# Token tower with two attention layers and a gated mixture of experts

A Trainium2 kernel in raw Bass, and a series of changes to it. Each change is traced through the code, then its result is given.

The kernel carries 2 sequences of 2048 rows in `h_all` as 16 chunks of 128 rows per sequence. A first loop over chunks runs causal attention with mean and variance normalised scores; a second loop, `a2`, normalises again and fills the fp16 high and low parts `qhh`, `ql`, `khl` and `v16`. A third loop runs causal softmax attention in blocks of 512 queries, with a row maximum taken first, and then the gate and the expert biases; a last loop applies the 8 experts. Each of the tensor, vector, scalar, Pool and sync engines has its own instruction stream, and the eight PSUM banks in `ps` are handed between the tensor, vector and scalar engines. Counting semaphores give the order, some of them started with a credit by vector memsets into `credit`.

## The inputs

The reference program's inputs, by name, type and shape:

~~~text
x: int32 [2, 2048]
L0_tok_W: float32 [128, 50257]
L0_tok_b: float32 [128]
L0_attn_w_qkv: float32 [128, 384]
L0_attn_w_out: float32 [128, 128]
L0_attn_b_out: float32 [128]
L0_attn_norm_g: float32 [1, 8, 1, 1]
L0_attn_norm_b: float32 [1, 8, 1, 1]
L0_ffn_ln_g: float32 [128]
L0_ffn_ln_b: float32 [128]
L0_ffn_Wq: float32 [128, 128]
L0_ffn_Wk: float32 [128, 128]
L0_ffn_Wv: float32 [128, 128]
L0_ffn_Wo: float32 [128, 128]
L0_ffn_qn_g: float32 [64]
L0_ffn_kn_g: float32 [64]
L0_ffn_gate_W: float32 [128, 8]
L0_ffn_gate_b: float32 [8]
L0_ffn_W1: float32 [8, 128, 512]
L0_ffn_b1: float32 [8, 512]
L0_ffn_W2: float32 [8, 512, 128]
L0_ffn_b2: float32 [8, 128]
~~~

## The kernel

This version passes the check below. Parts that the changes do not touch are left out, as marked.

~~~python
from contextlib import ExitStack
import numpy as np
import concourse.bass as bass
from concourse import mybir
F32 = mybir.dt.float32
F16 = mybir.dt.float16
I32 = mybir.dt.int32
ALU = mybir.AluOpType
ACT = mybir.ActivationFunctionType
AX = mybir.AxisListType.X
P = 128
B, N, D = 2, 2048, 128
NT = N // P
T = B * NT
HA, DA = 8, 16
HS, DS = 2, 64
E, FF = 8, 512
FT = FF // P
NQ = N // 512
CH = 512
LN_EPS = 1e-5
DOT_EPS = 1e-8 * D
L2_EPS = 1e-12
NEG = -60000.0
WS = 64.0
VW = 2 * DS + 1
C_ID, C_U, C_L, C_LAST, C_BLK, C_HEAD, C_INV, C_POS = 0, 128, 256, 384, 512, 640, 648, 664
C_END = C_POS + NT * D
R_TB, R_BO, R_GB, R_NG, R_NB = 0, 128, 256, 264, 272
R_END = 280
K_LG, K_LB, K_QG, K_KG, K_B1 = 0, 1, 2, 3, 4
K_END = K_B1 + E * FT
def tower(nc, ids, emb_rows, consts, consts16, rows, cols, w_qkv, w_out, w_sm, w_o, w_gate, w1, w2, b2, out):
    with ExitStack() as ctx:
        def sb(name, shape, dt=F32):
            return ctx.enter_context(nc.sbuf_tensor(name, shape, dt))
        def sem(name):
            return ctx.enter_context(nc.semaphore(name))
# ... lines 39 to 53 left out
        ln_eps, l2_eps = eps[:, 0:2], eps[:, 2:10]
        credit = sb("credit", [P, 16])
        h_all = sb("h_all", [P, T, D])
        khl = sb("khl", [P, HS, B * N], F16)
# ... lines 58 to 79 left out
        def early(*dims):
            n = int(np.prod(dims))
            piece = arena[:, taken[0]:taken[0] + n]
            taken[0] += n
            assert taken[0] <= 2 * E * FF
            names_ = "abcd"[:len(dims)]
            return piece if len(dims) == 1 else piece.rearrange(
                f"p ({' '.join(names_)}) -> p {' '.join(names_)}", **dict(zip(names_[1:], dims[1:])))
# ... lines 88 to 115 left out
        qkn = sb("qkn", [P, B, 4, 2, DS])
        mx = sb("mx", [P, 4, NQ])
        mpad = sb("mpad", [P, HS, 4, DS + 1], F16)
        p32 = sb("p32", [P, 2, CH])
# ... lines 120 to 132 left out
        hlo = blkf[:, 3 * CH:4 * CH].bitcast(F16).rearrange("p (u t) -> p u t", u=2)
        gs = sb("gs", [P, B * NQ, 4, E])
        ps = ctx.enter_context(nc.psum_tensor("ps", [P, 8, 512], F32))
        names = """load_c load_w load_s load_stage split_done gathered0 gathered setup
            stats veps rstd hb_ready xn_ready xnT_ps xnT_sb x0_link xsT_sb qkT_ps qkT_sb qkv_ps qkv_sb
            blk_ready dt_ps dt_sb sq_ready state_ps sg_ready x_ps cum_sb var_ready r_ready gr_ready grmu_ready
            coef ao_ready aoT_ps aoT_sb pr_ps h1_ready attn0 attnT0_ps attnT0_sb front_link core_link direct_link
            pos_ready stats2 st2_link rr_link rr_ready x2_ready x2T_ps hxT_sb qkv2_ps sqqk ss_ready rn_link rn_ready
            qkn_ready vhi_ready vlo_ready qkd_ps hi_ready lo_ready kh1_ready
            sm_ps sm_used max_link mneg mrow_ps mrow_sb s_ps p_ready plo_ready pv_done o_link o_used och_ready
            oT_ps oT_sb y_ps yhi_ready ylo_ready lg_ps lg_link lg_ready eg_ready gate_ready gT_ps gT_sb b2_ps h2_ready
            split_link hid_ps hid_ready hhi_ready hlo_ready w2_done eo_used stored"""
        S = {name: sem(name) for name in names.split()}
        NPIECE = (E * FF) // 1024
        CR = 2
        NEXP = B * NQ * E
# ... lines 149 to 151 left out
        def _(sp):
# ... lines 153 to 162 left out
            sp.dma_start(b2s[:], b2).then_inc(S["load_s"], 16)
            sp.wait_ge(S["h1_ready"], NT)
            for n in range(2 * NPIECE):
                if n >= 1:
                    sp.wait_ge(S["split_done"], n)
                src = (w1 if n < NPIECE else w2)[:, (n % NPIECE) * 1024:(n % NPIECE) * 1024 + 1024]
                sp.dma_start(stage, src).then_inc(S["load_stage"], 16)
            for c in range(NQ):
                with sp.Fori(0, B) as b:
                    sp.wait_ge(S["eo_used"], (2 * c + b + 1) * E * 4 + 8)
                    for r in range(4):
                        sp.dma_start(out[ds(b * N + c * CH + r * P, P), :],
                                     h_all[:, ds(8 * c + 2 * r + b, 1), :].rearrange("p a d -> p (a d)")
                                     ).then_inc(S["stored"], 16)
            sp.wait_ge(S["stored"], 16 * 4 * B * NQ)
        @block.gpsimd
        def _(pool):
# ... lines 180 to 193 left out
            def front(c, par, first=False):
# ... lines 195 to 198 left out
                if not first:
                    pool.wait_ge(S["h1_ready"], c - 1)
                g.tensor_tensor(hb[par], h_all[:, ds(2 * c, 2), :],
                                row[:, R_BO:R_BO + D].unsqueeze(1).to_broadcast([P, B, D]),
                                ALU.add).then_inc(S["hb_ready"], 1)
            def shifted(c, par):
                pool.wait_ge(S["xnT_sb"], c + 1)
                g.tensor_tensor(xsT[par], xnT[par], x0[:].unsqueeze(2).to_broadcast([P, B, P]), ALU.subtract
                                ).then_inc(S["xsT_sb"], 1)
            def q_blocks(c, par, first=False):
                pool.wait_ge(S["qkT_sb"], c + 1)
                for b in range(B):
                    if not first:
                        pool.wait_ge(S["dt_ps"], 2 * c + b - 1)
                    g.tensor_tensor(blkbuf[:, b],
                                    qkT[par][:, 1 if first else 0, b, :].unsqueeze(1).to_broadcast([P, HA, P]),
                                    head.unsqueeze(2).to_broadcast([P, HA, P]), ALU.mult
                                    ).then_inc(S["blk_ready"], 1)
# ... lines 217 to 261 left out
            def l2_factors(c):
                pool.wait_ge(S["ss_ready"], c + 1)
                g.tensor_tensor(ss[:, 1], ss[:, 0], l2_eps, ALU.add).then_inc(S["rn_link"], 1)
                pool.wait_ge(S["rn_link"], 2 * c + 2)
                g.tensor_tensor(ss[:, 2], ss[:, 1], mhalf[:, 0:8], ALU.pow).then_inc(S["rn_ready"], 1)
            def keys_high(c, par):
                for b in range(B):
                    pool.wait_ge(S["hi_ready"], 2 * c + b + 1)
                    g.tensor_copy(kh1[0:DS, :, ds(b * N + c * P, P)],
                                  khl[0:DS, :, ds(b * N + c * P, P)]).then_inc(S["kh1_ready"], 1)
# ... lines 272 to 295 left out
        def _(act):
            a = nc.scalar
            def front(c, par):
                act.wait_ge(S["xnT_ps"], c + 1)
                a.copy(xnT[par].rearrange("p b t -> p (b t)"), ps[:, 0, 0:B * P]).then_inc(S["xnT_sb"], 1)
                act.wait_ge(S["qkT_ps"], c + 1)
                a.copy(qkT[par].rearrange("p a b t -> p (a b t)"), ps[:, 1, :]).then_inc(S["qkT_sb"], 1)
            def cum_out(c):
                act.wait_ge(S["x_ps"], 2 * c + 2)
                a.copy(cum[:].rearrange("p b a d -> p b (a d)"), ps[:, 5:7, 0:2 * D]).then_inc(S["cum_sb"], 1)
            def ao_out(c):
                act.wait_ge(S["aoT_ps"], c + 1)
                a.copy(aoT.rearrange("p b t -> p (b t)"), ps[:, 0, B * P:]).then_inc(S["aoT_sb"], 1)
            front(0, 0)
            for b in range(B):
                act.wait_ge(S["attnT0_ps"], b + 1)
                a.copy(dtm[:, b].rearrange("p (z h) j -> p z (h j)", z=2), ps[:, 3:5, :]).then_inc(S["attnT0_sb"], 1)
            cum_out(0)
            ao_out(0)
            front(1, 1)
            def core(c, par, nxt):
                if nxt:
                    act.wait_ge(S["xnT_ps"], c + 2)
                    a.copy(xnT[par].rearrange("p b t -> p (b t)"), ps[:, 0, 0:B * P]).then_inc(S["xnT_sb"], 1)
                for b in range(B):
                    act.wait_ge(S["dt_sb"], 2 * c + b + 1)
                    a.activation(sq[:, b], dtm[:, b], ACT.Square).then_inc(S["sq_ready"], 1)
                if nxt:
                    act.wait_ge(S["qkT_ps"], c + 2)
                    a.copy(qkT[par].rearrange("p a b t -> p (a b t)"), ps[:, 1, :]).then_inc(S["qkT_sb"], 1)
                cum_out(c)
                ao_out(c)
            with act.Fori(1, NT - 2, 2) as c:
                for u in range(2):
                    core(c + u, u, True)
            core(NT - 1, 0, False)
            def a2(c, par):
                act.wait_ge(S["x2T_ps"], c + 1)
                a.activation(hxT[par][:].rearrange("p b t -> p (b t)"), ps[:, 0, B * P * par:B * P * (par + 1)],
                             ACT.Identity, bias=col[:, K_LB:K_LB + 1], scale=col[:, K_LG:K_LG + 1]
                             ).then_inc(S["hxT_sb"], 1)
                act.wait_ge(S["qkv2_ps"], c + 1)
                a.activation(qk2[:], ps[:, 1:3, 0:2 * D], ACT.Square).then_inc(S["sqqk"], 1)
                a.copy(v16[:, ds(2 * c, B), :, 0:DS],
                       ps[:, 1:3, 2 * D:3 * D].rearrange("p b (h d) -> p b h d", h=HS)).then_inc(S["vhi_ready"], 1)
                for b in range(B):
                    act.wait_ge(S["qkd_ps"], 2 * c + b + 1)
                    at = ds(b * N + c * P, P)
                    a.activation(qhh[:, :, at], ps[:, 3 + b, 0:2 * P].rearrange("p (h t) -> p h t", h=HS),
                                 ACT.Copy, scale=qkg8[:])
                    a.activation(khl[:, :, at], ps[:, 3 + b, 2 * P:4 * P].rearrange("p (h t) -> p h t", h=HS),
                                 ACT.Copy, scale=col[:, K_KG:K_KG + 1]).then_inc(S["hi_ready"], 1)
            with act.Fori(0, NT - 1, 2) as c:
                for u in range(2):
                    a2(c + u, u)
            def probs(s0, u, lo=0):
                act.wait_ge(S["s_ps"], s0 + 1)
                act.wait_ge(S["plo_ready"], s0 + 1)
                act.wait_ge(S["pv_done"], s0 + 1)
                a.activation(p32[:, u, lo:], ps[:, u, lo:], ACT.Exp)
                a.activation(phi[:, u, lo:], ps[:, u, lo:], ACT.Exp).then_inc(S["p_ready"], 1)
            base = 0
            for c in range(NQ):
                steps = 4 * c + 4
                with act.Fori(0, B) as b:
                    for h in range(HS):
                        it = 4 * c + 2 * b + h
                        act.wait_ge(S["mrow_ps"], it + 1)
                        a.copy(ql[DS:DS + 1, h, ds(b * N + c * CH, CH)], ps[DS:DS + 1, 4, :]).then_inc(S["mrow_sb"], 1)
                        s0 = base + (2 * b + h) * steps
                        for d in range(4):
                            probs(s0 + d, d % 2, d * P)
                        if c:
                            with act.Fori(0, c) as kb:
                                for i in range(4):
                                    probs(s0 + 4 + 4 * kb + i, i % 2)
                    m = 2 * c + b
                    act.wait_ge(S["oT_ps"], m + 1)
                    a.copy(oT, ps[:, 4, :]).then_inc(S["oT_sb"], 1)
                    act.wait_ge(S["y_ps"], m + 1)
                    a.copy(y32, ps[:, 5, :])
                    a.copy(yhi[:, ds(m * CH, CH)], ps[:, 5, :]).then_inc(S["yhi_ready"], 1)
                    act.wait_ge(S["lg_ready"], m + 1)
                    a.activation(gt[:, 1], gt[:, 0], ACT.Exp).then_inc(S["eg_ready"], 1)
                    act.wait_ge(S["gT_ps"], m + 1)
                    a.copy(gT[:], ps[0:E, 4, :]).then_inc(S["gT_sb"], 1)
                base += 4 * steps
            with act.Fori(0, NEXP) as n:
                for f in range(FT):
                    s = n * FT + f
                    act.wait_ge(S["hid_ps"], s + 1)
                    act.wait_ge(S["hlo_ready"], s + 1)
                    a.activation(hid[:, f % 2], ps[:, f % 2, :], ACT.Gelu_apprx_tanh,
                                 bias=col[:, ds(K_B1 + (n % E) * FT + f, 1)], scale=1.0 / WS
                                 ).then_inc(S["hid_ready"], 1)
        @block.vector
        def _(dve):
            v = nc.vector
            for i, name in enumerate(["sm_used", "p_ready", "plo_ready", "pv_done", "hid_ready", "hlo_ready", "w2_done"]):
                v.memset(credit[:, i:i + 1], 0.0).then_inc(S[name], CR)
            v.memset(credit[:, 15:16], 0.0).then_inc(S["eo_used"], 8)
            v.memset(kh1[DS:DS + 1, :, :], 1.0).then_inc(S["pos_ready"], 1)
            dve.wait_ge(S["load_w"], 80)
            v.tensor_scalar(qkg8[:], col[:, K_QG:K_QG + 1], float(DS) ** 0.5, None, ALU.mult).then_inc(S["pos_ready"], 1)
            v.tensor_tensor(pos, pos, row[:, R_TB:R_TB + D].unsqueeze(1).to_broadcast([P, NT, D]),
                            ALU.add).then_inc(S["pos_ready"], 1)
            dve.wait_ge(S["pos_ready"], 3)
            def embed(c, par):
                h = h_all[:, ds(2 * c, 2), :]
                v.tensor_tensor(h, h, cst[:, ds(C_POS + c * D, D)].unsqueeze(1).to_broadcast([P, B, D]),
                                ALU.add).then_inc(S["front_link"], 1)
                dve.wait_ge(S["front_link"], 2 * c + 1)
                v.memset(credit[:, 13:14], 0.0)
                for b in range(B):
                    last = v.bn_stats(st6[:, b], h_all[:, ds(2 * c + b, 1), :].rearrange("p a d -> p (a d)"))
                last.then_inc(S["front_link"], 1)
                dve.wait_ge(S["front_link"], 2 * c + 2)
                v.memset(credit[:, 13:14], 0.0)
                for b in range(B):
                    last = v.bn_aggr(mv[par][:, b], st6[:, b])
                last.then_inc(S["stats"], 1)
            def normed(c, par):
                dve.wait_ge(S["rstd"], c + 1)
                dve.wait_ge(S["stats"], c + 1)
                for b in range(B):
                    last = v.tensor_scalar(xn[par][:, b], h_all[:, ds(2 * c + b, 1), :].rearrange("p a d -> p (a d)"),
                                           mv[par][:, b, 0:1], rs[par][:, b:b + 1], ALU.subtract, ALU.mult)
                last.then_inc(S["xn_ready"], 1)
            def rows_out(c, par):
                for b in range(B):
                    dve.wait_ge(S["qkv_ps"], 2 * c + b + 1)
                    v.tensor_copy(qkv[par][:, b], ps[:, 2, 0:3 * D].rearrange("p (a d) -> p a d", d=D)
                                  ).then_inc(S["qkv_sb"], 1)
            def state_out(c):
                dve.wait_ge(S["state_ps"], 2 * c + B)
                for b in range(B):
                    v.tensor_tensor(sg[:, b], ps[:, 7, b * 2 * D:(b + 1) * 2 * D].rearrange("p (a d) -> p a d", d=D),
                                    blk.unsqueeze(1).to_broadcast([P, 2, D]), ALU.mult).then_inc(S["sg_ready"], 1)
            def h1_out(c, par):
                dve.wait_ge(S["pr_ps"], c + 1)
                dve.wait_ge(S["hb_ready"], c + 1)
                v.tensor_tensor(h_all[:, ds(2 * c, 2), :], ps[:, 0, B * P:].rearrange("p (b d) -> p b d", b=B),
                                hb[par], ALU.add).then_inc(S["h1_ready"], 1)
            dve.wait_ge(S["gathered0"], 16 * B)
            embed(0, 0)
# ... lines 441 to 449 left out
            def link(ins):
                nonlocal links
                links += 1
                ins.then_inc(S["direct_link"], 1)
                dve.wait_ge(S["direct_link"], links)
# ... lines 455 to 483 left out
            def core(c, par, nxt):
                if nxt:
                    embed(c + 1, par)
                for b in range(B):
                    if nxt and b == 1:
                        normed(c + 1, par)
                    dve.wait_ge(S["dt_ps"], 2 * c + b + 1)
                    dve.wait_ge(S["x_ps"], 2 * c + b - 1)
                    v.tensor_tensor(dtm[:, b], ps[:, 3:5, :].rearrange("p z (h j) -> p (z h) j", j=P),
                                    upper.unsqueeze(1).to_broadcast([P, HA, P]), ALU.mult).then_inc(S["dt_sb"], 1)
                state_out(c)
                q = qkv[1 - par][:, :, 0, :]
                k = 6 * (c - 1)
                dve.wait_ge(S["x_ps"], 2 * c + 2)
                dve.wait_ge(S["cum_sb"], c + 1)
                v.tensor_tensor(prod, ps[:, 5:7, :].rearrange("p b (a z d) -> p b a z d", z=2, d=D)[:, :, :, 0, :],
                                q.unsqueeze(2).to_broadcast([P, B, 2, D]), ALU.mult).then_inc(S["core_link"], 1)
                dve.wait_ge(S["core_link"], k + 1)
                v.tensor_reduce(ab[:].rearrange("p b a h -> p (b a h)"),
                                prod.rearrange("p b a (h e) -> p (b a h) e", e=DA), AX, ALU.add
                                ).then_inc(S["core_link"], 1)
                dve.wait_ge(S["core_link"], k + 2)
                inv = cst[:, ds(C_INV + c, 1)]
                v.tensor_scalar(sm[:, 0], ab[:, :, 0], inv, None, ALU.mult).then_inc(S["core_link"], 1)
                v.tensor_tensor(sm[:, 1], ps[:, 2, 3 * D:3 * D + 16].rearrange("p (b h) -> p b h", b=B), ab[:, :, 1],
                                ALU.add)
                dve.wait_ge(S["core_link"], k + 3)
                v.tensor_tensor(sm[:, 2], sm[:, 0], sm[:, 0], ALU.mult).then_inc(S["core_link"], 1)
                dve.wait_ge(S["core_link"], k + 4)
                v.scalar_tensor_tensor(sm[:, 4], sm[:, 1], inv, sm[:, 2], ALU.mult, ALU.subtract
                                       ).then_inc(S["core_link"], 1)
                dve.wait_ge(S["core_link"], k + 5)
                v.tensor_scalar(sm[:, 3], sm[:, 4], 0.0, DOT_EPS, ALU.max, ALU.add).then_inc(S["var_ready"], 1)
                if nxt:
                    rows_out(c + 1, par)
                dve.wait_ge(S["coef"], c + 1)
                v.tensor_tensor(ao.rearrange("p b (h e) -> p b h e", e=DA),
                                ps[:, 5:7, 3 * D:4 * D].rearrange("p b (h e) -> p b h e", e=DA),
                                sm[:, 5].unsqueeze(3).to_broadcast([P, B, HA, DA]), ALU.mult)
                v.tensor_tensor(ao2.rearrange("p b (h e) -> p b h e", e=DA),
                                ps[:, 5:7, D:2 * D].rearrange("p b (h e) -> p b h e", e=DA),
                                sm[:, 7].unsqueeze(3).to_broadcast([P, B, HA, DA]), ALU.mult
                                ).then_inc(S["core_link"], 1)
                dve.wait_ge(S["core_link"], k + 6)
                v.tensor_tensor(ao, ao, ao2, ALU.add).then_inc(S["ao_ready"], 1)
                h1_out(c, 1 - par)
            with dve.Fori(1, NT - 2, 2) as c:
                for u in range(2):
                    core(c + u, u, True)
            core(NT - 1, 0, False)
            def a2(c, par):
                dve.wait_ge(S["h1_ready"], c + 1)
                v.memset(credit[:, 13:14], 0.0)
                for b in range(B):
                    last = v.bn_stats(st2[:, b], h_all[:, ds(2 * c + b, 1), :].rearrange("p a d -> p (a d)"))
                last.then_inc(S["st2_link"], 1)
                dve.wait_ge(S["st2_link"], c + 1)
                v.memset(credit[:, 13:14], 0.0)
                for b in range(B):
                    last = v.bn_aggr(mv2[par][:, b], st2[:, b])
                last.then_inc(S["stats2"], 1)
                dve.wait_ge(S["stats2"], c + 1)
                dve.wait_ge(S["rr_ready"], c + 1)
                for b in range(B):
                    last = v.tensor_scalar(x2[par][:, b], h_all[:, ds(2 * c + b, 1), :].rearrange("p a d -> p (a d)"),
                                           mv2[par][:, b, 0:1], rr[par][:, 3, b:b + 1], ALU.subtract, ALU.mult)
                last.then_inc(S["x2_ready"], 1)
                dve.wait_ge(S["sqqk"], c + 1)
                v.tensor_reduce(ss[:, 0], qk2[:].rearrange("p b (g e) -> p (b g) e", e=DS), AX, ALU.add
                                ).then_inc(S["ss_ready"], 1)
                dve.wait_ge(S["vhi_ready"], c + 1)
                v.tensor_tensor(v16[:, ds(2 * c, B), :, DS + 1:],
                                ps[:, 1:3, 2 * D:3 * D].rearrange("p b (h e) -> p b h e", h=HS),
                                v16[:, ds(2 * c, B), :, 0:DS], ALU.subtract).then_inc(S["vlo_ready"], 1)
                dve.wait_ge(S["rn_ready"], c + 1)
                for b in range(B):
                    v.tensor_tensor(qkn[:, b], ps[:, 1 + b, 0:2 * D].rearrange("p (g e) -> p g e", e=DS)
                                    .unsqueeze(2).to_broadcast([P, 4, 2, DS]),
                                    ss[:, 2, 4 * b:4 * b + 4].unsqueeze(2).unsqueeze(3).to_broadcast([P, 4, 2, DS]),
                                    ALU.mult).then_inc(S["qkn_ready"], 1)
                for b in range(B):
                    at = ds(b * N + c * P, P)
                    dve.wait_ge(S["hi_ready"], 2 * c + b + 1)
                    v.scalar_tensor_tensor(ql[0:DS, :, at], ps[0:DS, 3 + b, 0:2 * P].rearrange("p (h t) -> p h t", h=HS),
                                           qkg8[0:DS], qhh[0:DS, :, at], ALU.mult, ALU.subtract)
                    v.scalar_tensor_tensor(khl[DS:, :, at], ps[DS:, 3 + b, 2 * P:].rearrange("p (h t) -> p h t", h=HS),
                                           col[DS:, K_KG:K_KG + 1], khl[DS:, :, at], ALU.mult, ALU.subtract
                                           ).then_inc(S["lo_ready"], 1)
            with dve.Fori(0, NT - 1, 2) as c:
                for u in range(2):
                    a2(c + u, u)
            def low_parts(s, u, lo=0):
                dve.wait_ge(S["p_ready"], s + 1 + CR)
                dve.wait_ge(S["pv_done"], s + 1)
                v.tensor_tensor(plo[:, u, lo:], p32[:, u, lo:], phi[:, u, lo:], ALU.subtract
                                ).then_inc(S["plo_ready"], 1)
            base, mbase = 0, 0
            for c in range(NQ):
                steps = 4 * c + 4
                with dve.Fori(0, B) as b:
# ... lines 584 to 594 left out
                        v.tensor_reduce(rl[:], mx[:, :, 0:c + 1], AX, ALU.max).then_inc(S["max_link"], 1)
                        dve.wait_ge(S["max_link"], it0 + h + 1)
                        v.tensor_scalar(mpad[:, h, :, DS], rl[:], -1.0, None, ALU.mult).then_inc(S["mneg"], 1)
                    for h in range(HS):
                        s0 = base + (2 * b + h) * steps
                        for d in range(4):
                            low_parts(s0 + d, d % 2, d * P)
                        if c:
                            with dve.Fori(0, c) as kb:
                                for i in range(4):
                                    low_parts(s0 + 4 + 4 * kb + i, i % 2)
                        it = it0 + h
                        dve.wait_ge(S["pv_done"], s0 + steps + CR)
                        if h == 0:
                            dve.wait_ge(S["oT_ps"], m)
                        o = ps[:, 6:8, 0:2 * VW].rearrange("p a (z e) -> p a z e", e=VW)
                        rlv = rl[:].rearrange("p (a z) -> p a z", a=2)
                        v.reciprocal(rlv, o[:, :, :, DS]).then_inc(S["o_link"], 1)
                        dve.wait_ge(S["o_link"], 2 * it + 1)
                        rlb = rlv.unsqueeze(3).to_broadcast([P, 2, 2, DS])
                        v.tensor_tensor(ot[:, 0].rearrange("p (a z) e -> p a z e", a=2), o[:, :, :, DS + 1:], rlb, ALU.mult)
                        v.tensor_tensor(ot[:, 1].rearrange("p (a z) e -> p a z e", a=2), o[:, :, :, 0:DS], rlb,
                                        ALU.mult).then_inc(S["o_used"], 1)
                        dve.wait_ge(S["o_used"], it + 1)
                        v.tensor_tensor(och[:, :, h * DS:(h + 1) * DS], ot[:, 0], ot[:, 1], ALU.add
                                        ).then_inc(S["och_ready"], 1)
                        v.memset(credit[:, 14:15], 0.0).then_inc(S["o_link"], 1)
                    dve.wait_ge(S["yhi_ready"], m + 1)
                    v.tensor_tensor(ylo[:, ds(m * CH, CH)], ps[:, 5, :], yhi[:, ds(m * CH, CH)], ALU.subtract
                                    ).then_inc(S["ylo_ready"], 1)
                    dve.wait_ge(S["lg_ps"], m + 1)
                    v.tensor_tensor(gt[:, 2], ps[:, 4, 0:4 * E].rearrange("p (r e) -> p r e", e=E),
                                    row[:, R_GB:R_GB + E].unsqueeze(1).to_broadcast([P, 4, E]), ALU.add
                                    ).then_inc(S["lg_link"], 1)
                    dve.wait_ge(S["lg_link"], 5 * m + 1)
                    v.tensor_reduce(gl[:, 0], gt[:, 2], AX, ALU.max).then_inc(S["lg_link"], 1)
                    dve.wait_ge(S["lg_link"], 5 * m + 2)
                    v.tensor_tensor(gt[:, 0], gt[:, 2], gl[:, 0].unsqueeze(2).to_broadcast([P, 4, E]), ALU.subtract
# ... lines 633 to 635 left out
                    dve.wait_ge(S["lg_link"], 5 * m + 3)
                    v.reciprocal(gl[:, 2], gl[:, 1]).then_inc(S["lg_link"], 1)
                    dve.wait_ge(S["lg_link"], 5 * m + 4)
                    v.tensor_tensor(gt[:, 3], gt[:, 1], gl[:, 2].unsqueeze(2).to_broadcast([P, 4, E]), ALU.mult
                                    ).then_inc(S["gate_ready"], 1)
                    dve.wait_ge(S["gate_ready"], m + 1)
                    v.tensor_scalar(gs[:, ds(m, 1)].rearrange("p a r e -> p (a r) e"), gt[:, 3], 1.0 / WS, None, ALU.mult
                                    ).then_inc(S["lg_link"], 1)
                    dve.wait_ge(S["b2_ps"], m + 1)
                    hc = h_all[:, ds(8 * c + b, 4, step=2), :]
                    v.tensor_tensor(hc, ps[:, 5, :].rearrange("p (r d) -> p r d", r=4), hc, ALU.add
                                    ).then_inc(S["h2_ready"], 1)
                base += 4 * steps
                mbase += 4 * steps
            dve.wait_ge(S["h2_ready"], B * NQ)
            dve.wait_ge(S["lg_link"], 5 * B * NQ)
            def high_parts(n, f):
                s = n * FT + f
                dve.wait_ge(S["hid_ready"], s + 1 + CR)
                dve.wait_ge(S["w2_done"], s + 1)
                v.tensor_copy(hhi[:, f % 2], hid[:, f % 2]).then_inc(S["hhi_ready"], 1)
            def add_expert(n, par):
                dve.wait_ge(S["w2_done"], n * FT + FT + CR)
                dve.wait_ge(S["eo_used"], n * 4 + 8)
                m = n // E
                for r in range(4):
                    hr = h_all[:, ds((m // 2) * 8 + m % 2 + 2 * r, 1), :].rearrange("p a d -> p (a d)")
                    v.scalar_tensor_tensor(hr, ps[:, 2 + par, r * D:(r + 1) * D],
                                           gs[:, ds(m, 1), r, ds(n % E, 1)].rearrange("p a e -> p (a e)"), hr,
                                           ALU.mult, ALU.add).then_inc(S["eo_used"], 1)
            for u in range(2):
                for f in range(FT):
# ... lines 668 to 672 left out
                    for f in range(FT):
                        high_parts(n + u, f)
                        if f == 1:
                            add_expert(n + u - 1, 1 - u)
            add_expert(NEXP - 1, 1)
        @block.tensor
        def _(pe):
            t_ = nc.tensor
            def mm(o, l, r, start=True, stop=True):
                return t_.matmul(o, l, r, start=start, stop=stop, skip_group_check=True)
            def xn_T(c, par, first=False):
                pe.wait_ge(S["xn_ready"], c + 1)
                if not first:
                    pe.wait_ge(S["xnT_sb"], c)
                    pe.wait_ge(S["h1_ready"], c - 1)
                for b in range(B):
                    last = t_.transpose(ps[:, 0, b * P:(b + 1) * P], xn[par][:, b], ident)
                last.then_inc(S["xnT_ps"], 1)
            def project(c, par, first=False):
                pe.wait_ge(S["xnT_sb"], c + 1)
                pe.wait_ge(S["xsT_sb"], c + 1)
                if not first:
                    pe.wait_ge(S["qkT_sb"], c)
                mm(ps[:, 1, 0:B * P], wqkv[:, 0], xnT[par].rearrange("p b t -> p (b t)"))
                mm(ps[:, 1, B * P:], wqkv[:, 1], xsT[par].rearrange("p b t -> p (b t)")).then_inc(S["qkT_ps"], 1)
                if not first:
                    pe.wait_ge(S["var_ready"], c)
                for b in range(B):
                    if not (first and b == 0):
# ... lines 702 to 705 left out
            def out_project(c):
                pe.wait_ge(S["ao_ready"], c + 1)
                for b in range(B):
                    last = t_.transpose(ps[:, 0, (B + b) * P:(B + b + 1) * P], ao[:, b], ident)
                last.then_inc(S["aoT_ps"], 1)
                pe.wait_ge(S["aoT_sb"], c + 1)
                for b in range(B):
                    last = mm(ps[:, 0, (B + b) * P:(B + b + 1) * P], aoT[:, b], wout[:])
                last.then_inc(S["pr_ps"], 1)
# ... lines 715 to 756 left out
            def core(c, par, nxt):
                cur = 1 - par
                for b in range(B):
                    pe.wait_ge(S["blk_ready"], 2 * c + b + 1)
                    pe.wait_ge(S["dt_sb"], 2 * c + b)
                    for z in range(2):
                        last = mm(ps[:, 3 + z, :], qkT[cur][:, 1, b],
                                  blkbuf[:, b].rearrange("p (z h) j -> p z (h j)", z=2)[:, z])
                    last.then_inc(S["dt_ps"], 1)
                    sums(c, cur, b)
                    if nxt and b == 0:
                        xn_T(c + 1, par)
                for b in range(B):
                    pe.wait_ge(S["dt_sb"], 2 * c + b + 1)
                    for h in range(HA):
                        mm(ps[:, 5 + b, 3 * D + h * DA:3 * D + (h + 1) * DA], dtm[:, b, h],
                           qkv[cur][:, b, 2, h * DA:(h + 1) * DA], start=False)
                    pe.wait_ge(S["sq_ready"], 2 * (c - 1) + b + 1)
                    for h in range(HA):
                        last = mm(ps[:, 2, 3 * D + b * HA + h:3 * D + b * HA + h + 1], sq[:, b, h], ones[:])
                    last.then_inc(S["x_ps"], 1)
                if nxt:
                    project(c + 1, par)
                out_project(c)
            with pe.Fori(1, NT - 2, 2) as c:
                for u in range(2):
                    core(c + u, u, True)
            core(NT - 1, 0, False)
            pe.wait_ge(S["load_s"], 80)
            def a2(c, par):
                pe.wait_ge(S["x2_ready"], c + 1)
                for b in range(B):
                    last = t_.transpose(ps[:, 0, (B * par + b) * P:(B * par + b + 1) * P], x2[par][:, b], ident)
                last.then_inc(S["x2T_ps"], 1)
                pe.wait_ge(S["hxT_sb"], c + 1)
                pe.wait_ge(S["qkn_ready"], 2 * c)
                for b in range(B):
                    last = mm(ps[:, 1 + b, 0:3 * D], hxT[par][:, b], wsm[:])
                last.then_inc(S["qkv2_ps"], 1)
                for b in range(B):
                    pe.wait_ge(S["qkn_ready"], 2 * c + b + 1)
                    pe.wait_ge(S["lo_ready"], 2 * c)
                    for i in range(4):
                        last = t_.transpose(ps[:, 3 + b, i * P:(i + 1) * P],
                                            qkn[:, b, i].rearrange("p z e -> p (z e)"), ident)
                    last.then_inc(S["qkd_ps"], 1)
            with pe.Fori(0, NT - 1, 2) as c:
                for u in range(2):
                    a2(c + u, u)
            pe.wait_ge(S["hi_ready"], T)
            pe.wait_ge(S["lo_ready"], T)
            pe.wait_ge(S["kh1_ready"], T)
            pe.wait_ge(S["vlo_ready"], NT)
            base, mbase = 0, 0
            for c in range(NQ):
                steps = 4 * c + 4
                with pe.Fori(0, B) as b:
                    m = 2 * c + b
                    q0 = b * N + c * CH
                    for h in range(HS):
                        for r in range(4):
                            for kb in range(c + 1):
                                j = r * (c + 1) + kb
                                k = mbase + (2 * b + h) * steps + j
                                w = CH if kb < c else (r + 1) * P
                                pe.wait_ge(S["sm_used"], k + 1)
                                last = mm(ps[:, 2 + j % 2, 0:w], qhh[:, h, ds(q0 + r * P, P)],
                                          khl[:, h, ds(b * N + kb * CH, w)], stop=kb < c)
                                if kb == c:
                                    last = mm(ps[:, 2 + j % 2, w - P:w], ident16, neg_qk, start=False)
                                last.then_inc(S["sm_ps"], 1)
                    for h in range(HS):
                        it = 4 * c + 2 * b + h
                        s0 = base + (2 * b + h) * steps
                        pe.wait_ge(S["mneg"], it + 1)
                        pe.wait_ge(S["mrow_sb"], it)
                        pe.wait_ge(S["gT_sb"], m)
                        for r in range(4):
                            last = mm(ps[0:DS + 1, 4, r * P:(r + 1) * P], mpad[:, h, r], ident16)
                        last.then_inc(S["mrow_ps"], 1)
                        pe.wait_ge(S["mrow_sb"], it + 1)
                        def scores(s, u, kt, lo=0, diag=False):
                            pe.wait_ge(S["p_ready"], s + 1)
                            at = ds(b * N + kt * P, P)
                            q = ds(q0 + lo, CH - lo)
                            mm(ps[:, u, lo:], khl[:, h, at], qhh[:, h, q], stop=False)
                            last = mm(ps[:, u, lo:], kh1[:, h, at], ql[:, h, q], start=False, stop=not diag)
                            if diag:
                                last = mm(ps[:, u, lo:lo + P], ident16, neg_kq, start=False)
                            last.then_inc(S["s_ps"], 1)
                        def values(s, u, kt, r0=0, first=False):
                            pe.wait_ge(S["plo_ready"], s + 1 + CR)
                            for r in range(r0, 4):
                                o = ps[:, 6 + r // 2, (r % 2) * VW:(r % 2 + 1) * VW]
                                vt = v16[:, ds(2 * kt + b, 1), h, :].rearrange("p a e -> p (a e)")
                                mm(o, phi[:, u, r * P:(r + 1) * P], vt, start=first and r % 2 == 0)
                                last = mm(o[:, 0:DS + 1], plo[:, u, r * P:(r + 1) * P], vt[:, 0:DS + 1], start=False)
                            last.then_inc(S["pv_done"], 1)
                        scores(s0, 0, 4 * c, 0, True)
                        pe.wait_ge(S["o_used"], it)
                        for d in range(4):
                            if d < 3:
                                scores(s0 + d + 1, (d + 1) % 2, 4 * c + d + 1, (d + 1) * P, True)
                            elif c:
                                scores(s0 + 4, 0, 0)
                            values(s0 + d, d % 2, 4 * c + d, d, d == 0)
                        def off_block(kb, last_one):
                            for i in range(4):
                                if not (last_one and i == 3):
                                    scores(s0 + 5 + 4 * kb + i, (i + 1) % 2, 4 * kb + i + 1)
                                values(s0 + 4 + 4 * kb + i, i % 2, 4 * kb + i)
                        if c > 1:
                            with pe.Fori(0, c - 1) as kb:
                                off_block(kb, False)
                        if c:
                            off_block(c - 1, True)
                    pe.wait_ge(S["och_ready"], 2 * m + 2)
                    for r in range(4):
                        last = t_.transpose(ps[:, 4, r * P:(r + 1) * P], och[:, r], ident)
                    last.then_inc(S["oT_ps"], 1)
                    pe.wait_ge(S["oT_sb"], m + 1)
                    pe.wait_ge(S["h2_ready"], m)
                    mm(ps[:, 5, :], wo[:], oT).then_inc(S["y_ps"], 1)
                    pe.wait_ge(S["yhi_ready"], m + 1)
                    for r in range(4):
                        last = mm(ps[:, 4, r * E:(r + 1) * E], y32[:, r * P:(r + 1) * P], wgate[:])
                    last.then_inc(S["lg_ps"], 1)
                    pe.wait_ge(S["gate_ready"], m + 1)
                    for r in range(4):
                        last = t_.transpose(ps[0:E, 4, r * P:(r + 1) * P], gt[:, 3, r], ident)
                    last.then_inc(S["gT_ps"], 1)
                    pe.wait_ge(S["gT_sb"], m + 1)
                    pe.wait_ge(S["ylo_ready"], m + 1)
                    for r in range(4):
                        last = mm(ps[:, 5, r * D:(r + 1) * D], gT[:, r * P:(r + 1) * P], b2s[:])
                    last.then_inc(S["b2_ps"], 1)
                base += 4 * steps
                mbase += 4 * steps
            pe.wait_ge(S["split_done"], 2 * NPIECE)
            pe.wait_ge(S["ylo_ready"], B * NQ)
            pe.wait_ge(S["p_ready"], base + CR)
            def up(n, f):
                pe.wait_ge(S["hid_ready"], n * FT + f + 1)
                w = ds((n % E) * FF + f * P, P)
                y = ds((n // E) * CH, CH)
                o = ps[:, f % 2, :]
                mm(o, w1hi[:, w], yhi[:, y], stop=False)
                mm(o, w1hi[:, w], ylo[:, y], start=False, stop=False)
                mm(o, w1lo[:, w], yhi[:, y], start=False).then_inc(S["hid_ps"], 1)
            def down(n, f, par):
                pe.wait_ge(S["hlo_ready"], n * FT + f + 1 + CR)
                if f == 0:
                    pe.wait_ge(S["eo_used"], 4 * n + 4)
                wi = (n % E) * FT + f
                for r in range(4):
# ... lines 912 to 956 left out
def kernel(**inputs):
# ... lines 958 to 964 left out
    cols = np.concatenate([a["L0_ffn_ln_g"][:, None], a["L0_ffn_ln_b"][:, None],
                           np.tile(a["L0_ffn_qn_g"], 2)[:, None], np.tile(a["L0_ffn_kn_g"], 2)[:, None],
# ... lines 967 to 982 left out
    args = [nc.dram_tensor(k, v.shape, _mybir.dt.from_np(v.dtype), kind="ExternalInput").ap()
            for k, v in arrays.items()]
    args.append(nc.dram_tensor("out", (B * N, D), F32, kind="ExternalOutput").ap())
# ... lines 986 to 989 left out
~~~

## The check

Each version is built for the chip and then run in the instruction-level simulator with its race detector on. The run must end, and the outputs must be finite and agree with the reference within bounds. A version can fail by a data race (a PSUM bank conflict among them), a semaphore race, a deadlock, NaN or inf, wrong values, a read of memory that it has not written, or a refusal by the build. The simulator fills memory that was never written with NaN and refuses most reads of bytes that still belong to an earlier tile.

## Change 1, to the kernel above

~~~diff
--- before.py
+++ after.py
@@ -370,7 +370,7 @@
                                 for i in range(4):
                                     probs(s0 + 4 + 4 * kb + i, i % 2)
                     m = 2 * c + b
-                    act.wait_ge(S["oT_ps"], m + 1)
+                    act.wait_ge(S["oT_ps"], 1 + m + 1)
                     a.copy(oT, ps[:, 4, :]).then_inc(S["oT_sb"], 1)
                     act.wait_ge(S["y_ps"], m + 1)
                     a.copy(y32, ps[:, 5, :])
@@ -393,7 +393,9 @@
             v = nc.vector
             for i, name in enumerate(["sm_used", "p_ready", "plo_ready", "pv_done", "hid_ready", "hlo_ready", "w2_done"]):
                 v.memset(credit[:, i:i + 1], 0.0).then_inc(S[name], CR)
-            v.memset(credit[:, 15:16], 0.0).then_inc(S["eo_used"], 8)
+            v.memset(credit[:, 14:15], 0.0).then_inc(S["eo_used"], 8)
+            for i, name in enumerate(["oT_ps", "mrow_sb", "gT_sb", "o_used", "h2_ready", "qkn_ready", "lo_ready"]):
+                v.memset(credit[:, 7 + i:8 + i], 0.0).then_inc(S[name], 1)
             v.memset(kh1[DS:DS + 1, :, :], 1.0).then_inc(S["pos_ready"], 1)
             dve.wait_ge(S["load_w"], 80)
             v.tensor_scalar(qkg8[:], col[:, K_QG:K_QG + 1], float(DS) ** 0.5, None, ALU.mult).then_inc(S["pos_ready"], 1)
@@ -606,7 +608,7 @@
                         it = it0 + h
                         dve.wait_ge(S["pv_done"], s0 + steps + CR)
                         if h == 0:
-                            dve.wait_ge(S["oT_ps"], m)
+                            dve.wait_ge(S["oT_ps"], 1 + m)
                         o = ps[:, 6:8, 0:2 * VW].rearrange("p a (z e) -> p a z e", e=VW)
                         rlv = rl[:].rearrange("p (a z) -> p a z", a=2)
                         v.reciprocal(rlv, o[:, :, :, DS]).then_inc(S["o_link"], 1)
@@ -615,7 +617,7 @@
                         v.tensor_tensor(ot[:, 0].rearrange("p (a z) e -> p a z e", a=2), o[:, :, :, DS + 1:], rlb, ALU.mult)
                         v.tensor_tensor(ot[:, 1].rearrange("p (a z) e -> p a z e", a=2), o[:, :, :, 0:DS], rlb,
                                         ALU.mult).then_inc(S["o_used"], 1)
-                        dve.wait_ge(S["o_used"], it + 1)
+                        dve.wait_ge(S["o_used"], 1 + it + 1)
                         v.tensor_tensor(och[:, :, h * DS:(h + 1) * DS], ot[:, 0], ot[:, 1], ALU.add
                                         ).then_inc(S["och_ready"], 1)
                         v.memset(credit[:, 14:15], 0.0).then_inc(S["o_link"], 1)
@@ -647,7 +649,7 @@
                                     ).then_inc(S["h2_ready"], 1)
                 base += 4 * steps
                 mbase += 4 * steps
-            dve.wait_ge(S["h2_ready"], B * NQ)
+            dve.wait_ge(S["h2_ready"], 1 + B * NQ)
             dve.wait_ge(S["lg_link"], 5 * B * NQ)
             def high_parts(n, f):
                 s = n * FT + f
@@ -789,13 +791,13 @@
                     last = t_.transpose(ps[:, 0, (B * par + b) * P:(B * par + b + 1) * P], x2[par][:, b], ident)
                 last.then_inc(S["x2T_ps"], 1)
                 pe.wait_ge(S["hxT_sb"], c + 1)
-                pe.wait_ge(S["qkn_ready"], 2 * c)
+                pe.wait_ge(S["qkn_ready"], 1 + 2 * c)
                 for b in range(B):
                     last = mm(ps[:, 1 + b, 0:3 * D], hxT[par][:, b], wsm[:])
                 last.then_inc(S["qkv2_ps"], 1)
                 for b in range(B):
-                    pe.wait_ge(S["qkn_ready"], 2 * c + b + 1)
-                    pe.wait_ge(S["lo_ready"], 2 * c)
+                    pe.wait_ge(S["qkn_ready"], 1 + 2 * c + b + 1)
+                    pe.wait_ge(S["lo_ready"], 1 + 2 * c)
                     for i in range(4):
                         last = t_.transpose(ps[:, 3 + b, i * P:(i + 1) * P],
                                             qkn[:, b, i].rearrange("p z e -> p (z e)"), ident)
@@ -829,12 +831,12 @@
                         it = 4 * c + 2 * b + h
                         s0 = base + (2 * b + h) * steps
                         pe.wait_ge(S["mneg"], it + 1)
-                        pe.wait_ge(S["mrow_sb"], it)
-                        pe.wait_ge(S["gT_sb"], m)
+                        pe.wait_ge(S["mrow_sb"], 1 + it)
+                        pe.wait_ge(S["gT_sb"], 1 + m)
                         for r in range(4):
                             last = mm(ps[0:DS + 1, 4, r * P:(r + 1) * P], mpad[:, h, r], ident16)
                         last.then_inc(S["mrow_ps"], 1)
-                        pe.wait_ge(S["mrow_sb"], it + 1)
+                        pe.wait_ge(S["mrow_sb"], 1 + it + 1)
                         def scores(s, u, kt, lo=0, diag=False):
                             pe.wait_ge(S["p_ready"], s + 1)
                             at = ds(b * N + kt * P, P)
@@ -853,7 +855,7 @@
                                 last = mm(o[:, 0:DS + 1], plo[:, u, r * P:(r + 1) * P], vt[:, 0:DS + 1], start=False)
                             last.then_inc(S["pv_done"], 1)
                         scores(s0, 0, 4 * c, 0, True)
-                        pe.wait_ge(S["o_used"], it)
+                        pe.wait_ge(S["o_used"], 1 + it)
                         for d in range(4):
                             if d < 3:
                                 scores(s0 + d + 1, (d + 1) % 2, 4 * c + d + 1, (d + 1) * P, True)
@@ -875,7 +877,7 @@
                         last = t_.transpose(ps[:, 4, r * P:(r + 1) * P], och[:, r], ident)
                     last.then_inc(S["oT_ps"], 1)
                     pe.wait_ge(S["oT_sb"], m + 1)
-                    pe.wait_ge(S["h2_ready"], m)
+                    pe.wait_ge(S["h2_ready"], 1 + m)
                     mm(ps[:, 5, :], wo[:], oT).then_inc(S["y_ps"], 1)
                     pe.wait_ge(S["yhi_ready"], m + 1)
                     for r in range(4):
@@ -885,7 +887,7 @@
                     for r in range(4):
                         last = t_.transpose(ps[0:E, 4, r * P:(r + 1) * P], gt[:, 3, r], ident)
                     last.then_inc(S["gT_ps"], 1)
-                    pe.wait_ge(S["gT_sb"], m + 1)
+                    pe.wait_ge(S["gT_sb"], 1 + m + 1)
                     pe.wait_ge(S["ylo_ready"], m + 1)
                     for r in range(4):
                         last = mm(ps[:, 5, r * D:(r + 1) * D], gT[:, r * P:(r + 1) * P], b2s[:])
~~~

The change gives seven semaphores an initial count of 1 from the vector engine and adds 1 to the waits on them shown in the diff. Two things are to be checked: whether both `o_used` waits, on the vector and tensor engines, count that credit, and whether `pe.wait_ge(S["lo_ready"], T)` covers the last writes of `ql` and `khl` before the scores read them.

Each head raises `o_used` once, on its second product into `ot`, and the memset adds 1 before all of them. The vector wait `1 + it + 1` is the credit plus `it + 1` heads, so this head's product is included. The tensor wait `1 + it` is the credit plus `it` heads, so the previous head's reads of banks 6 and 7 are over. With 16 heads the total is 17, which the largest wait, 17, reaches.

`lo_ready` rises 32 times in `a2`, and `T` is 32. With the credit, the wait passes after 31 rises, which leaves out `c = 15`, `b = 1`: columns 3968 to 4095 of `ql` and `khl`. On the tensor engine only the block `c = 3`, `b = 1` reads those columns.

Before that block the tensor engine has passed `pe.wait_ge(S["mneg"], it + 1)` for `it` 0 to 13. The vector engine raises `mneg` after its `a2` loop. The Trainium skill's page "PSUM — Partial Sum Buffer" states that the VectorE queue is strict FIFO and that engine increments fire on completion, so the last pair is written by then.

Verdict: it passes the check.

Result: the version passed the check.

## Change 2, on top of change 1

~~~diff
--- before.py
+++ after.py
@@ -806,7 +806,7 @@
                 for u in range(2):
                     a2(c + u, u)
             pe.wait_ge(S["hi_ready"], T)
-            pe.wait_ge(S["lo_ready"], T)
+            pe.wait_ge(S["lo_ready"], 1 + T)
             pe.wait_ge(S["kh1_ready"], T)
             pe.wait_ge(S["vlo_ready"], NT)
             base, mbase = 0, 0
~~~

The change raises the tensor engine's wait on `lo_ready` after the `a2` loop from `T` to `1 + T`. Two things are to be checked: whether `lo_ready` reaches `1 + T` from the initial memset and the increments in the vector engine's `a2`, and whether every wait on the other six credited semaphores counts its initial increment.

The memset raises `lo_ready` by 1. The vector `a2` raises it once for each `b` in each of 16 chunks, on the write of `khl[DS:, :, at]`, which is 32 more. `T` is 2 × 16 = 32, so `1 + T` is 33, exactly the final count. None of those 32 writes waits for the tensor code behind this line: the in-loop wait `1 + 2 * c` asks for at most 31. The line is reached, and it now covers the last write.

The other six have these totals and largest waits. `oT_ps` ends at 9; the scalar engine waits `1 + m + 1`, at most 9, and the vector engine `1 + m`. `mrow_sb` ends at 17, against `1 + it` and `1 + it + 1`. `gT_sb` ends at 9, against `1 + m` and `1 + m + 1`. `o_used` ends at 17, against `1 + it + 1` and `1 + it`. `h2_ready` ends at 9, against `1 + m` and `1 + B * NQ`. `qkn_ready` ends at 33, against `1 + 2 * c` and `1 + 2 * c + b + 1`. Each of these waits counts the credit, and none exceeds its total.

Verdict: it passes the check.

Result: the version passed the check.

## Change 3, on top of change 2

~~~diff
--- before.py
+++ after.py
@@ -877,7 +877,7 @@
                         last = t_.transpose(ps[:, 4, r * P:(r + 1) * P], och[:, r], ident)
                     last.then_inc(S["oT_ps"], 1)
                     pe.wait_ge(S["oT_sb"], m + 1)
-                    pe.wait_ge(S["h2_ready"], 1 + m)
+                    pe.wait_ge(S["h2_ready"], m)
                     mm(ps[:, 5, :], wo[:], oT).then_inc(S["y_ps"], 1)
                     pe.wait_ge(S["yhi_ready"], m + 1)
                     for r in range(4):
@@ -887,7 +887,7 @@
                     for r in range(4):
                         last = t_.transpose(ps[0:E, 4, r * P:(r + 1) * P], gt[:, 3, r], ident)
                     last.then_inc(S["gT_ps"], 1)
-                    pe.wait_ge(S["gT_sb"], 1 + m + 1)
+                    pe.wait_ge(S["gT_sb"], m + 1)
                     pe.wait_ge(S["ylo_ready"], m + 1)
                     for r in range(4):
                         last = mm(ps[:, 5, r * D:(r + 1) * D], gT[:, r * P:(r + 1) * P], b2s[:])
~~~

The change lowers by 1 the tensor engine's wait on `h2_ready` before the `wo` matmul and its wait on `gT_sb` before the `b2s` matmuls. Two things are to be checked: whether the vector engine's previous read of `ps[:, 5, :]` is ordered before the `wo` matmul overwrites it, and whether the scalar engine's copy into `gT` is ordered before the `b2s` matmuls read it.

The vector add into `hc` reads `ps[:, 5, :]` for block `m - 1` and brings `h2_ready` to `1 + m`, so a wait for `m` does not include it. The tensor engine also waits `pe.wait_ge(S["och_ready"], 2 * m + 2)` before block `m`'s transposes. The vector engine raises that count with block `m`'s two `och` adds, which stand behind the `hc` add in its strict FIFO queue with many instructions between. The bank 5 read is over before the `wo` matmul.

`gT` is written only by the scalar `a.copy(gT[:], ps[0:E, 4, :])`, which first waits for `gT_ps` at `m + 1`. The tensor engine raises `gT_ps` with the transposes that stand just before the `b2s` matmuls. At `m = 0` the lowered wait asks `gT_sb` for 1, and the initial memset has supplied it. `ylo_ready` is also at 1, since the vector engine writes `ylo` before `gate_ready`.

Nothing is left to hold the tensor engine. The first `b2s` matmul reads `gT[:, r * P:(r + 1) * P]` while the copy still waits for the transposes, so it reads a `gT` that was never written.

Verdict: it reads memory that it has not written, or goes out of bounds.

Result: the version read memory that it had not written, or went out of bounds.

~~~text
RuntimeError: Attempt to read data for sbuf tensor gT (id: 63) accessed memory that's uninitialized
~~~

## Change 4, on top of change 2

~~~diff
--- before.py
+++ after.py
@@ -608,7 +608,7 @@
                         it = it0 + h
                         dve.wait_ge(S["pv_done"], s0 + steps + CR)
                         if h == 0:
-                            dve.wait_ge(S["oT_ps"], 1 + m)
+                            dve.wait_ge(S["oT_ps"], m)
                         o = ps[:, 6:8, 0:2 * VW].rearrange("p a (z e) -> p a z e", e=VW)
                         rlv = rl[:].rearrange("p (a z) -> p a z", a=2)
                         v.reciprocal(rlv, o[:, :, :, DS]).then_inc(S["o_link"], 1)
@@ -617,7 +617,7 @@
                         v.tensor_tensor(ot[:, 0].rearrange("p (a z) e -> p a z e", a=2), o[:, :, :, DS + 1:], rlb, ALU.mult)
                         v.tensor_tensor(ot[:, 1].rearrange("p (a z) e -> p a z e", a=2), o[:, :, :, 0:DS], rlb,
                                         ALU.mult).then_inc(S["o_used"], 1)
-                        dve.wait_ge(S["o_used"], 1 + it + 1)
+                        dve.wait_ge(S["o_used"], it + 1)
                         v.tensor_tensor(och[:, :, h * DS:(h + 1) * DS], ot[:, 0], ot[:, 1], ALU.add
                                         ).then_inc(S["och_ready"], 1)
                         v.memset(credit[:, 14:15], 0.0).then_inc(S["o_link"], 1)
~~~

The change lowers by 1 two vector engine waits, on `oT_ps` before the first head's output and on `o_used` before the `och` add. Two things are to be checked: whether the previous block's transposes of `och` are ordered before `och` is rewritten, and whether both products in `ot` are complete when the add reads them.

The transposes of `och` in block `m - 1` bring `oT_ps` to `1 + m`, so a wait for `m` alone admits the rewrite one block early. The vector engine has, however, already waited on `b2_ps` in block `m - 1`. Those matmuls stand behind the tensor wait on `oT_sb`, which the scalar copy raises only after its own wait, `1 + m + 1` in that block's count, on `oT_ps`. The old `och` has been read.

`ot` gets two products: `ot[:, 0]` without an increment, then `ot[:, 1]`, which raises `o_used`. With the credit, this head's rise brings the count to `it + 2`. The wait now asks for `it + 1`, already met by the credit and the earlier heads; at `it = 0` the memset alone meets it.

The last count that holds the add is thus `o_link` at `2 * it + 1`, from the reciprocal. Both products come after it, so the add reads `ot[:, 0]` and `ot[:, 1]` with no order to their writes. The Trainium skill's page "VectorE: DVE Perf Modes" states that the DRAIN does not make a same-engine read after write safe.

Verdict: it fails with a data race.

Result: the version failed with a data race.

~~~text
RaceCondition: Single-core race (core 0)
READ(ot) without proper synchronization with prior op WRITE(ot) which is DVE instruction #720, but this READ is only synchronized with DVE instructions through #719.
Prior Instruction I-2318 : DVE TensorTensor wait:S[o_link]>=R[DVE_tmp_2315] out=[dt.float32@ot_set:[[512, 128], [1, 256]]] in=[dt.float32@ps_set+3137:[[4096, 128], [512, 2], [129, 2], [1, 64]], dt.float32@rl_set:[[4, 128], [1, 4], [0, 64]]] op=AluOpType.mult 
Current Instruction I-2321 : DVE TensorTensor wait:S[o_used]>=R[DVE_tmp_2266] out=[dt.float32@och_set:[[512, 128], [128, 4], [1, 64]]] in=[dt.float32@ot_set:[[512, 128], [1, 256]], dt.float32@ot_set+256:[[512, 128], [1, 256]]] op=AluOpType.add  update:S[och_ready]++1
~~~

## Change 5, to the kernel above

~~~diff
--- before.py
+++ after.py
@@ -532,13 +532,13 @@
                     core(c + u, u, True)
             core(NT - 1, 0, False)
             def a2(c, par):
+                dve.wait_ge(S["pos_ready"], 2)
                 dve.wait_ge(S["h1_ready"], c + 1)
-                v.memset(credit[:, 13:14], 0.0)
                 for b in range(B):
                     last = v.bn_stats(st2[:, b], h_all[:, ds(2 * c + b, 1), :].rearrange("p a d -> p (a d)"))
                 last.then_inc(S["st2_link"], 1)
+                dve.wait_ge(S["pos_ready"], 2)
                 dve.wait_ge(S["st2_link"], c + 1)
-                v.memset(credit[:, 13:14], 0.0)
                 for b in range(B):
                     last = v.bn_aggr(mv2[par][:, b], st2[:, b])
                 last.then_inc(S["stats2"], 1)
@@ -684,7 +684,7 @@
                 pe.wait_ge(S["xn_ready"], c + 1)
                 if not first:
                     pe.wait_ge(S["xnT_sb"], c)
-                    pe.wait_ge(S["h1_ready"], c - 1)
+                    pe.wait_ge(S["xsT_sb"], c)
                 for b in range(B):
                     last = t_.transpose(ps[:, 0, b * P:(b + 1) * P], xn[par][:, b], ident)
                 last.then_inc(S["xnT_ps"], 1)
~~~

The change replaces the two `credit` memsets in the vector engine's `a2` with waits on `pos_ready`, and replaces the `h1_ready` wait in `xn_T` with one on `xsT_sb`. Two things are to be checked: whether `bn_stats` and `bn_aggr` read completed `h_all` and `st2` values, and whether the `h1_out` read of `ps` bank 0 is ordered before the transposes in `xn_T` write that bank.

Chunk `c` of `h_all` gets its last write before `a2` in `h1_out`, which raises `h1_ready`; `dve.wait_ge(S["h1_ready"], c + 1)` counts that write. The second `bn_stats` raises `st2_link`, and `bn_aggr` waits for `c + 1`. The Trainium skill's page "VectorE: DVE Perf Modes" states that a semaphore, or one intervening DVE op, removes the stale same-engine read, so the waits suffice without the memsets. `pos_ready` reached 3 before the first `embed`, so both new waits pass at once.

In the loop, `xn_T(c)` runs inside `core(c - 1)`, and the last earlier vector read of bank 0 is `h1_out` of chunk `c - 2`. `xn_T` still has `pe.wait_ge(S["xn_ready"], c + 1)`. The vector engine raises that count in `normed(c)`, inside its own `core(c - 1)`, behind `h1_out` of chunk `c - 2` and all of `embed(c)` in a strict FIFO queue. The bank 0 read is therefore over.

The new wait cannot block there: `project(c - 1)`, ahead of `core(c - 1)` in the tensor stream, already waited for `xsT_sb` at `c`.

Verdict: it passes the check.

Result: the version passed the check.

## Change 6, on top of change 2

~~~diff
--- before.py
+++ after.py
@@ -855,7 +855,7 @@
                                 last = mm(o[:, 0:DS + 1], plo[:, u, r * P:(r + 1) * P], vt[:, 0:DS + 1], start=False)
                             last.then_inc(S["pv_done"], 1)
                         scores(s0, 0, 4 * c, 0, True)
-                        pe.wait_ge(S["o_used"], 1 + it)
+                        pe.wait_ge(S["o_used"], it)
                         for d in range(4):
                             if d < 3:
                                 scores(s0 + d + 1, (d + 1) % 2, 4 * c + d + 1, (d + 1) * P, True)
~~~

The change lowers by 1 the tensor engine's wait on `o_used`, which stands between the first `scores` call and the first `values` call of each head. Two things are to be checked: whether the vector engine's reads of `ps` banks 6 and 7 for the previous head precede the first `values` matmul, and whether the `plo_ready` count awaited in `values` belongs to the matching `low_parts` step.

Banks 6 and 7 are read for head `it - 1` by the reciprocal and the two products into `ot`; the second product brings `o_used` to `it + 1`. The tensor wait now asks for `it`, so it does not include that product. The `scores` call before it writes only `ps[:, u, lo:]`, bank 0 or 1. Each `values` call then starts with `pe.wait_ge(S["plo_ready"], s + 1 + CR)`.

For the first step `s` is `s0`. The credit is `CR`, 2, and `low_parts` raises `plo_ready` once per step. Vector and tensor engines number steps alike: `s0 = base + (2 * b + h) * steps`, four diagonal steps, then `s0 + 4 + 4 * kb + i`, which is 4c + 4 in all. The count `s0 + 3` therefore needs `low_parts(s0)` of this same head.

The vector engine issues `low_parts(s0)` after the previous head's code, where `dve.wait_ge(S["o_used"], 1 + it + 1)`, with that head's `it`, has held it until the second product finished. All reads of banks 6 and 7 precede `plo_ready`, and so precede the first `values` matmul.

Verdict: it passes the check.

Result: the version passed the check.
